# A change to a kernel

A Trainium2 kernel in raw Bass. Each change is traced through the code before it is run; then its result is given, and at the end why.

## The inputs

From the reference program:

~~~python
kernel_name = 'mk_vit_tower_postln_d1_tok_img1024_r4_62faad'
~~~

The reference program's inputs, by name, type and shape:

~~~text
x: float32 [64, 3, 96, 96]
L0_tok_g1: float32 [768]
L0_tok_b1: float32 [768]
L0_tok_W_mlp: float32 [768, 256]
L0_tok_b_mlp: float32 [256]
L0_tok_g2: float32 [256]
L0_tok_b2: float32 [256]
L0_attn_ln0_w: float32 [256]
L0_attn_ln0_b: float32 [256]
L0_attn_ln1_w: float32 [4, 256]
L0_attn_ln1_b: float32 [4, 256]
L0_attn_ln2_w: float32 [4, 256]
L0_attn_ln2_b: float32 [4, 256]
L0_attn_time_decay: float32 [4, 256]
L0_attn_time_first: float32 [4, 256]
L0_attn_tmk: float32 [4, 256]
L0_attn_tmv: float32 [4, 256]
L0_attn_tmr: float32 [4, 256]
L0_attn_Wk: float32 [4, 256, 256]
L0_attn_Wv: float32 [4, 256, 256]
L0_attn_Wr: float32 [4, 256, 256]
L0_attn_Wo: float32 [4, 256, 256]
L0_attn_cmk: float32 [4, 256]
L0_attn_cmr: float32 [4, 256]
L0_attn_Wck: float32 [4, 1024, 256]
L0_attn_Wcv: float32 [4, 256, 1024]
L0_attn_Wcr: float32 [4, 256, 256]
L0_ffn_ln1_g: float32 [256]
L0_ffn_ln1_b: float32 [256]
L0_ffn_Wqkv: float32 [256, 768]
L0_ffn_Wproj: float32 [256, 256]
L0_ffn_ln2_g: float32 [256]
L0_ffn_ln2_b: float32 [256]
L0_ffn_Wgate: float32 [256, 8]
L0_ffn_W1: float32 [8, 256, 1024]
L0_ffn_b1: float32 [8, 1024]
L0_ffn_W2: float32 [8, 1024, 256]
L0_ffn_b2: float32 [8, 256]
~~~

## The kernel

This version passes the check below. Parts that the changes do not touch are left out, as marked.

~~~python
from contextlib import ExitStack
import concourse.bass as bass
from concourse import mybir
P = 128
D = 256
NB = D // P
IMAGES, T = 64, 36
N = IMAGES * T
CHUNKS = 4
CI = IMAGES // CHUNKS
CT = CI * T
HALF = CT // 2
TILES = [(0, 128), (128, 128), (256, 128), (384, 128), (512, 64)]
NT = len(TILES)
GROUPS = [(0, 1), (2, 3), (4,)]
LAYERS = 4
FF = 1024
FB = FF // P
PATCH = 768
KP = PATCH // P
TP = T + 1
CP = CI * TP
# ... lines 23 to 28 stand in the diff
class Made:
    def __init__(self, sem, per, steps=CHUNKS, ahead=1):
        self.sem, self.per, self.steps, self.ahead = sem, per, steps, ahead
    def at(self, step, j=None):
        layer, c = step
        j = self.per if j is None else j
        if isinstance(layer, int):
            return self.per * (self.steps * layer + c + self.ahead) + j
        return layer * (self.steps * self.per) + (self.per * (c + self.ahead) + j)
def later(step, k):
    return step[0], step[1] + k
def bass_vit_tower(nc, t, out):
    with ExitStack() as ctx:
        def sb(name, shape, dt=F32):
            return ctx.enter_context(nc.sbuf_tensor(name, shape, dt))
        X = sb("X", [P, CHUNKS * NT, D])
        H0 = sb("H0", [P, CHUNKS * NT, D])
        ident = sb("ident", [P, P])
        half_neg = sb("half_neg", [P, 8])
# ... lines 48 to 55 left out
def tokenizer(nc, t, X, H0, ident, half_neg):
    EPS_TOK, EPS_0 = -1e-05, 1e-05
    with ExitStack() as ctx:
        def sb(name, shape, dt=F32):
            return ctx.enter_context(nc.sbuf_tensor("tok_" + name, shape, dt))
        sems = []
        def sem(name):
            sems.append(ctx.enter_context(nc.semaphore("tok_" + name)))
            return sems[-1]
        W = sb("W", [P, KP, D])
        ones = sb("ones", [P, P])
        b1c = sb("b1c", [P, KP, P])
        g1b1 = sb("g1b1", [P, 2, KP])
        rows = sb("rows", [P, 5, D])
# ... lines 70 to 76 stand in the diff
        Y = sb("Y", [P, NT, D])
        Z = sb("Z", [P, NT, D])
        Z0 = sb("Z0", [P, NT, D])
        Z1 = sb("Z1", [P, NT, D])
        psY = ctx.enter_context(nc.psum_tensor("tok_psY", [P, NT, 512], F32))
        psC = ctx.enter_context(nc.psum_tensor("tok_psC", [P, 2, 512], F32))
        w_in = sem("w_in")
        p_in = [sem("p_in0"), sem("p_in1")]
        const = sem("const")
        carrier = sem("carrier")
        diag0 = sem("diag0")
        w_scaled = sem("w_scaled")
        col_mean = sem("col_mean")
        w_ready = sem("w_ready")
# ... lines 91 to 98 stand in the diff
        h0_scaled = sem("h0_scaled")
        h0_made = sem("h0_made")
        h0_mv = sem("h0_mv")
        z0_made = sem("z0_made")
# ... lines 103 to 108 stand in the diff
                nc.sync.dma_start(W[:], t["W_mlp"]).then_inc(w_in, 16)
                nc.sync.dma_start(g1b1[:], t["g1b1"]).then_inc(w_in, 16)
                nc.sync.dma_start(rows[:], t["rows"]).then_inc(w_in, 16)
                with nc.sync.Fori(0, CHUNKS // pair) as n:
                    for c in range(pair):
                        sp.wait_ge(y_ready, n * (pair * NT) + 1)
                        sp.sem_inc(carrier, 1)
                        sp.wait_ge(patch_mv, n * pair + 1)
                        nc.sync.dma_start(pT[c][:], t["patchesT"][bass.ds(n * pair + c, 1)]
                                          .rearrange("a p k n -> p (a k) n")).then_inc(p_in[c], 16)
                        src = t["patches"][bass.ds(n * pair + c, 1)].rearrange("a n f -> (a n) f")
                        nc.sync.dma_start(pR[c][:, 0:4, :], src[0:512, :].rearrange("(i p) f -> p i f", p=P)
                                          ).then_inc(p_in[c], 16)
                        nc.sync.dma_start(pR[c][0:64, 4, :], src[512:576, :]).then_inc(p_in[c], 16)
            @block.gpsimd
            def _(pool):
                pool.sem_inc(x_made, 1)
                nc.gpsimd.memset(ones[:], 1.0).then_inc(const, 1)
                nc.gpsimd.memset(half_neg[:], -0.5).then_inc(const, 1)
                nc.gpsimd.memset(ident[:], 0.0).then_inc(diag0, 1)
                nc.gpsimd.memset(mv[:], 1.0).then_inc(const, 1)
                pool.wait_ge(diag0, 1)
                nc.gpsimd.affine_select(out=ident[:], in_=ident[:], compare_op=ALU.not_equal, fill=1.0, base=0,
# ... lines 132 to 142 stand in the diff
                        nc.gpsimd.tensor_tensor(mid(i, r), src(i, r), rows[0:r, row, :], ALU.mult).then_inc(scaled, 1)
                    for i, (_, r) in enumerate(TILES):
# ... lines 145 to 160 stand in the diff
                dve.sem_inc(y_made, 1)
                dve.wait_ge(w_in, 48)
                dve.wait_ge(const, 4)
                for k in range(KP):
                    nc.vector.tensor_scalar(b1c[:, k, :], ones[:], g1b1[:, 1, k:k + 1], None, ALU.mult).then_inc(d, 1)
                dve.wait_ge(col_mean, 1)
                nc.vector.tensor_tensor(bias[:], psC[:, 1, 0:D], rows[:, 0, :], ALU.add).then_inc(d, 1)
                for k in range(KP):
                    nc.vector.tensor_scalar(W[:, k, :], W[:, k, :], g1b1[:, 0, k:k + 1], None, ALU.mult).then_inc(w_scaled, 1)
# ... lines 170 to 172 left out
                for k in range(KP):
                    nc.vector.tensor_tensor(W[:, k, :], W[:, k, :], Y[:, 0, :], ALU.subtract).then_inc(w_ready, 1)
                def statistics(n, c, k, src, ready, done, base):
                    for i, (_, r) in enumerate(TILES):
                        dve.wait_ge(ready, n * (pair * NT) + (c * NT + i + 1 + (ready is y_made)))
                        a = nc.vector.bn_stats(st[0:r, i, 0, :], src(i, r))
                    a.then_inc(d, 1)
                    dve.wait_ge(d, base)
                    dve.sem_inc(carrier, 1)
                    for i, (_, r) in enumerate(TILES):
# ... lines 183 to 221 stand in the diff
                pe.wait_ge(w_in, 48)
                pe.wait_ge(d, KP)
                for k in range(KP):
                    a = nc.tensor.matmul(psC[:, 1, 0:D], b1c[:, k, :], W[:, k, :], start=(k == 0), stop=(k == KP - 1))
                a.then_inc(col_mean, 1)
                pe.wait_ge(w_scaled, KP)
                for k in range(KP):
                    a = nc.tensor.matmul(psC[:, 0, 0:D], ones[:], W[:, k, :], start=(k == 0), stop=(k == KP - 1))
# ... lines 230 to 245 left out
def rwkv(nc, t, X, ident, half_neg):
    EPS = 1e-05
    with ExitStack() as ctx:
        def sb(name, shape, dt=F32):
            return ctx.enter_context(nc.sbuf_tensor("rw_" + name, shape, dt))
        def psum(name, shape):
            return ctx.enter_context(nc.psum_tensor("rw_" + name, shape, F32))
        def sem(name):
            return ctx.enter_context(nc.semaphore("rw_" + name))
        def made(name, per, ahead=1):
            return Made(sem(name), per, ahead=ahead)
# ... lines 257 to 272 left out
        vr = sb("vr", [P, 2, NT])
# ... lines 274 to 282 left out
        K = sb("K", [P, NB, CP])
        V = sb("V", [P, NB, CP])
        R = sb("R", [P, NB, CP])
# ... lines 286 to 288 left out
        E = sb("E", [P, 3, NB, CP])
        EV = sb("EV", [P, NB, CP])
# ... lines 291 to 298 left out
        ps_t = psum("ps_t", [P, 2, 512])
        ps_tok = psum("ps_tok", [P, 2, 512])
        pk_in = sem("pk_in")
        carrier = sem("carrier")
        pk_made = sem("pk_made")
        zeroed = sem("zeroed")
# ... lines 305 to 359 left out
        def credit(eng, *sems):
            for s in sems:
                eng.sem_inc(s.sem, s.ahead * s.per)
# ... lines 363 to 372 left out
        with nc.Block() as block:
            @block.sync
            def _(sp):
# ... lines 376 to 386 left out
                with nc.sync.Fori(0, LAYERS - 1) as l:
                    sp.wait_ge(a_ready.sem, a_ready.at((l, 3)))
                    sp.sem_inc(carrier, 1)
                    load(Wa.rearrange("p s b n -> p (s b n)"), "Wkvr", l + 1, wa_in)
                    sp.wait_ge(wo_ready.sem, wo_ready.at((l, 3)))
                    load(flat(Wo), "Wo", l + 1, wo_in)
                    sp.wait_ge(ck_ready.sem, ck_ready.at((l, 3)))
                    load(flat(Wck), "Wck", l + 1, wck_in)
                    sp.wait_ge(cr_ready.sem, cr_ready.at((l, 3)))
                    load(flat(Wcr), "Wcr", l + 1, wcr_in)
                    sp.wait_ge(cv_ready.sem, cv_ready.at((l, 3)))
# ... lines 398 to 407 stand in the diff
                pool.wait_ge(zeroed, 7)
                nc.gpsimd.memset(reset[:].rearrange("p (n t) -> p n t", t=TP)[:, :, 0:1], 2 * NEVER).then_inc(zeroed, 1)
                credit(pool, ve1, ve2, rs1_made, rs2_made, sigmoid, gated, res2)
                def root(mv, vr_, rs_, stats, ve, done, step):
                    pool.wait_ge(stats.sem, stats.at(step))
                    pool.sem_inc(carrier, 1)
                    nc.gpsimd.tensor_scalar(vr_, mv[:, :, 1], 1.0, EPS, ALU.mult, ALU.add).then_inc(ve.sem, 1)
                    pool.wait_ge(ve.sem, ve.at(step))
                    nc.gpsimd.tensor_tensor(rs_, vr_, half_neg[:, 0:NT], ALU.pow).then_inc(done.sem, 1)
                norm1 = lambda s: root(mv1, vr[:, 0, :], rs1[:], mv1_made, ve1, rs1_made, s)
                norm2 = lambda s: root(mv2, vr[:, 1, :], rs2[:], mv2_made, ve2, rs2_made, s)
                def step(s):
                    norm2(s)
                    if has(s, 2):
                        norm1(later(s, 2))
                    residual2(s)
                def residual2(s):
                    for q, tiles in enumerate(GROUPS):
                        r = TILES[tiles[0]][1]
                        of = slice(tiles[0], tiles[-1] + 1)
# ... lines 428 to 431 left out
                    for q, tiles in enumerate(GROUPS):
                        r = TILES[tiles[0]][1]
                        of = slice(tiles[0], tiles[-1] + 1)
# ... lines 435 to 448 left out
            def _(pe):
                credit(pe, t1_ready, t2_ready, a_ready, wo_ready, ck_ready, cr_ready, cv_ready)
                wait = lambda m, s, j=None: pe.wait_ge(m.sem, m.at(s, j))
                def transposes(xn, made_, ready, bank, free, s):
                    for q, tiles in enumerate(GROUPS):
                        wait(made_, s, tiles[-1] + 1)
                        free(q)
                        if TILES[tiles[0]][1] < P:
                            pe.sem_inc(carrier, 1)
                        dst = ps_t[:, bank(q), :]
                        width = sum(TILES[i][1] for i in tiles)
                        for i in tiles:
                            r = TILES[i][1]
                            at = TILES[i][0] - TILES[tiles[0]][0]
                            for b in range(NB):
                                a = nc.tensor.transpose(dst[:, b * width + at:b * width + at + r],
                                                        xn[0:r, i, b * P:(b + 1) * P], ident[0:r, 0:r])
                        a.then_inc(ready.sem, 1)
# ... lines 467 to 549 left out
                def step(s):
                    weights(wo_in, s)
                    output(s)
                    if has(s, 1):
                        weights(wa_in, later(s, 1))
                        keys(later(s, 1), range(4), later(s, -1))
                    t2(s)
                    if has(s, 1):
                        keys(later(s, 1), (4, 5), None)
                    if has(s, 2):
                        t1(later(s, 2))
                    weights(wck_in, s)
                    channel_keys(s)
                    weights(wcr_in, s)
                    channel_gate(s)
                    weights(wcv_in, s)
                    channel_values(s)
# ... lines 567 to 576 left out
            def _(act):
# ... lines 578 to 584 left out
                def evict(ready, h, par, par_copied, out_, bank, s, layer):
                    act.wait_ge(par_copied, layer + 1)
                    for q, tiles in enumerate(GROUPS):
                        width = sum(TILES[i][1] for i in tiles)
                        first = TILES[tiles[0]][0]
# ... lines 590 to 650 left out
                def step(s):
                    if has(s, 1):
                        keys(later(s, 1), range(4))
                    t2(s)
                    if has(s, 1):
                        keys(later(s, 1), (4, 5))
                    if has(s, 2):
                        t1(later(s, 2))
                    channel_keys(s, (0, 1))
                    if has(s, 1):
                        exponentials(later(s, 1), 0)
                    channel_keys(s, (2, 3))
                    if has(s, 1):
                        exponentials(later(s, 1), 1)
# ... lines 665 to 671 stand in the diff
                exponentials((0, 0), 0)
                exponentials((0, 0), 1)
                with nc.scalar.Fori(0, LAYERS - 1) as l:
                    for c in range(CHUNKS):
                        step((l, c))
                for c in range(CHUNKS):
                    step((LAYERS - 1, c))
            @block.vector
            def _(dve):
                credit(dve, res1, st1, st2, mv1_made, mv2_made, xn1_made, xn2_made, dh1, dh2, mixa, mixb, pp_made,
                       ex_made, ev_made, bb_made, aa_made, n1_made, n2_made, nu_made, c1_made, den_made, inv_made,
# ... lines 683 to 689 stand in the diff
                nc.vector.tensor_scalar(pk[:, :, CMK:CMR + 1, :], pk[:, :, CMK:CMR + 1, :], -1.0, None, ALU.add
                                        ).then_inc(pk_made, 1)
                dve.wait_ge(pk_made, 4)
                def tile(s, i):
                    return s[1] % CHUNKS * NT + i
                def statistics(s, bs, st_, mv, mv_made, ready):
                    for i, (_, r) in enumerate(TILES):
                        ready(i)
                        a = nc.vector.bn_stats(bs[0:r, i, :], X[0:r, tile(s, i), :])
                    a.then_inc(st_.sem, 1)
                    wait(st_, s)
                    dve.sem_inc(carrier, 1)
                    for i, (_, r) in enumerate(TILES):
                        a = nc.vector.bn_aggr(mv[0:r, i, :], bs[0:r, i, :])
                    a.then_inc(mv_made.sem, 1)
# ... lines 705 to 711 left out
                def statistics1(s):
                    def ready(i):
                        if i == 0 and not (isinstance(s[0], int) and CHUNKS * s[0] + s[1] < CHUNKS):
                            wait(res2, later(s, -CHUNKS))
                    statistics(s, bs1, st1, mv1, mv1_made, ready)
                def statistics2(s):
                    statistics(s, bs2, st2, mv2, mv2_made, lambda i: wait(res1, s, i + 1))
                norm1 = lambda s: normalise(s, mv1, mv1_made, rs1, rs1_made, xn1, xn1_made, t1_ready)
# ... lines 720 to 726 left out
                def differences(s, h, out_, done):
# ... lines 728 to 730 left out
                    first = lambda x: x[:, :, :].rearrange("p b (n t) -> p (b n) t", t=T)[:, :, 0:1]
# ... lines 732 to 738 left out
                def mix_a(s):
# ... lines 740 to 764 left out
                def scan(s, between=lambda: None):
# ... lines 766 to 809 left out
                    nc.vector.tensor_tensor(ys[:, :, :].rearrange("p b (n t) -> p (b n) t", t=T), tok2(K), tok2(BB),
                                            ALU.mult).then_inc(ys_made.sem, 1)
                def step(s):
                    residual1(s)
                    statistics2(s)
                    if has(s, 2):
                        statistics1(later(s, 2))
                    norm2(s)
                    if has(s, 2):
                        norm1(later(s, 2))
# ... lines 820 to 830 stand in the diff
                for c in range(CHUNKS):
                    step((LAYERS - 1, c))
def attention(nc, t, X, H0, H2, LG, exp_in, ident, half_neg):
# ... lines 834 to 845 left out
    with ExitStack() as ctx:
        def sb(name, shape, dt=F32):
            return ctx.enter_context(nc.sbuf_tensor("at_" + name, shape, dt))
        def psum(name, shape, dt=F32):
            return ctx.enter_context(nc.psum_tensor("at_" + name, shape, dt))
        def made(name, per):
            return Made(ctx.enter_context(nc.semaphore("at_" + name)), per, 1)
        def sem(name):
            return ctx.enter_context(nc.semaphore("at_" + name))
# ... lines 855 to 866 left out
        st = sb("st", [P, 3, NT, 6])
        mv = sb("mv", [P, 3, NT, 2])
        vr = sb("vr", [P, 3, NT])
        rs = sb("rs", [P, 3, NT])
        S = sb("S", [P, NT, D])
# ... lines 872 to 902 left out
        carrier = sem("carrier")
# ... lines 904 to 907 left out
        h0_made = made("h0_made", NT)
# ... lines 909 to 915 left out
        x_made = made("x_made", NT)
# ... lines 917 to 940 left out
        def credit(eng, *sems):
            for s in sems:
                eng.sem_inc(s.sem, s.per)
        combos = [(x, b, h) for x in range(2) for b in range(NB) for h in range(2)]
        SLOTS = {3: (0,), 4: (1,), 5: (2,), 6: (3,), 7: (4,), 8: (5,), 9: (6,), 10: (7,)}
        def tile(s, i):
            if isinstance(s[0], int):
                return slice((s[0] + s[1]) * NT + i, (s[0] + s[1]) * NT + i + 1)
            return bass.ds(s[0] * NT + (s[1] * NT + i), 1)
        def chunks(eng, front, first_pair, body):
            front((0, 0))
            first_pair((0, 0))
            with eng.Fori(0, CHUNKS - 1) as n:
                body((n, 0), (n, 1))
            body((CHUNKS - 1, 0), None)
# ... lines 956 to 1034 left out
                def transposes(xn, made_, ready, free, s):
                    for q, tiles in enumerate(GROUPS):
                        wait(made_, s, tiles[-1] + 1)
                        free(q)
                        if TILES[tiles[0]][1] < P:
                            pe.sem_inc(carrier, 1)
                        width = sum(TILES[i][1] for i in tiles)
                        for i in tiles:
                            r = TILES[i][1]
                            at = TILES[i][0] - TILES[tiles[0]][0]
                            for b in range(NB):
                                a = nc.tensor.transpose(ps_a[:, q % 2, b * width + at:b * width + at + r],
                                                        xn[0:r, i, b * P:(b + 1) * P], ident[0:r, 0:r])
                        a.then_inc(ready.sem, 1)
# ... lines 1049 to 1415 left out
def experts(nc, t, X, H0, H2, LG, exp_in, exp_out, out):
    EPS = 1e-05
    E = 8
# ... lines 1419 to 1421 left out
    with ExitStack() as ctx:
        def sb(name, shape, dt=F32):
            return ctx.enter_context(nc.sbuf_tensor("ex_" + name, shape, dt))
        def sem(name):
            return ctx.enter_context(nc.semaphore("ex_" + name))
# ... lines 1427 to 1444 left out
        before = sb("before", [P, E, TT], BF16)
# ... lines 1446 to 1539 left out
        S = sb("S", [P, TT, D])
        st = sb("st", [P, TT, 6])
        mv = sb("mv", [P, TT, 2])
        vr = sb("vr", [P, TT])
        rs = sb("rs", [P, TT])
# ... lines 1545 to 1551 left out
        y_made = sem("y_made")
        stored = sem("stored")
        ones_in = sem("ones_in")
        with nc.Block() as block:
# ... lines 1556 to 1579 left out
            def _(dve):
                V = nc.vector
# ... lines 1582 to 1615 left out
def expert_products(nc, t, exp_in, exp_out):
    E = 8
    TURN = 2
    with ExitStack() as ctx:
        def sb(name, shape, dt=F32):
            return ctx.enter_context(nc.sbuf_tensor("ep_" + name, shape, dt))
        def psum(name, shape, dt=F32):
            return ctx.enter_context(nc.psum_tensor("ep_" + name, shape, dt))
        def made(name, per):
            return Made(ctx.enter_context(nc.semaphore("ep_" + name)), per, TURN, TURN)
        ident = sb("ident", [P, P])
        W1 = sb("W1", [P, TURN, NB, FF])
        W2 = sb("W2", [P, TURN, FB, D])
# ... lines 1629 to 1636 stand in the diff
        ps_y = psum("ps_y", [P, 2, 512])
        diag = ctx.enter_context(nc.semaphore("ep_diag"))
        carrier = ctx.enter_context(nc.semaphore("ep_carrier"))
        w1_in = [ctx.enter_context(nc.semaphore(f"ep_w1_in{c}")) for c in range(TURN)]
        w2_in = [ctx.enter_context(nc.semaphore(f"ep_w2_in{c}")) for c in range(TURN)]
        x_in = [ctx.enter_context(nc.semaphore(f"ep_x_in{c}")) for c in range(TURN)]
# ... lines 1643 to 1650 stand in the diff
            for s in sems:
                eng.sem_inc(s.sem, s.ahead * s.per)
        with nc.Block() as block:
            @block.sync
            def _(sp):
                wait = lambda m, s, j=None: sp.wait_ge(m.sem, m.at(s, j))
                def load(c, e):
                    one = (lambda v: v[e:e + 1]) if isinstance(e, int) else (lambda v: v[bass.ds(e, 1)])
                    rows = one(exp_in[0:E * CT, :].rearrange("(e r) d -> e r d", e=E))
                    nc.sync.dma_start(xr[:, c, 0:4, :], rows[:, 0:4 * P, :].rearrange("e (i p) d -> p (e i) d", p=P)
# ... lines 1661 to 1676 left out
                with nc.sync.Fori(0, E // TURN - 1) as n:
                    for c in range(TURN):
                        store(c, (n, c), n * TURN + c)
                        load(c, n * TURN + (TURN + c))
                for c in range(TURN):
                    store(c, (E // TURN - 1, c), E - TURN + c)
                for c in range(TURN):
                    sp.wait_ge(y_stored[c], 32 + 32 * E // TURN)
            @block.gpsimd
            def _(pool):
                nc.gpsimd.memset(ident[:], 0.0).then_inc(diag, 1)
# ... lines 1688 to 1765 stand in the diff
    E, TT = 8, CHUNKS * NT
    valid = np.array([[p < TILES[i % NT][1] for i in range(TT)] for p in range(P)])
    carry = np.ones((P, E, TT), np.float32)
# ... lines 1769 to 1823 left out
~~~

## The check

Each version is built for the chip and then run in the instruction-level simulator with its race detector on. The run must end, and the outputs must be finite and agree with the reference within bounds. A version can fail by a data race, a semaphore race, a deadlock, NaN or inf, wrong values, a read of memory that it has not written, or a refusal by the build. The simulator fills memory that was never written with NaN and refuses most reads of bytes that still belong to an earlier tile.

## Change 1, to the kernel above

~~~diff
--- before.py
+++ after.py
@@ -23,6 +23,7 @@
 NEVER = -1e38
 F32 = mybir.dt.float32
 BF16 = mybir.dt.bfloat16
+F16 = mybir.dt.float16
 ALU = mybir.AluOpType
 ACT = mybir.ActivationFunctionType
 AX = mybir.AxisListType
@@ -70,7 +71,8 @@
         bias = sb("bias", [P, D])
         pT = [sb(f"pT{i}", [P, KP, CT]) for i in range(2)]
         pR = [sb(f"pR{i}", [P, NT, PATCH]) for i in range(2)]
-        st = sb("st", [P, NT, 2, 6])
+        st0 = sb("st0", [P, NT, 2, 6])
+        st = sb("st", [P, NT, 1, 6])
         mv = sb("mv", [P, 3, NT, 2])
         vr = sb("vr", [P, 3, NT])
         rs = sb("rs", [P, 3, NT])
@@ -91,8 +93,9 @@
         y_ready = sem("y_ready")
         patch_mv = sem("patch_mv")
         d = sem("d")
-        rstd = sem("rstd")
-        var_eps = sem("var_eps")
+        patch_st = sem("patch_st")
+        rstd = [sem(f"rstd{k}") for k in range(3)]
+        var_eps = [sem(f"var_eps{k}") for k in range(3)]
         y_made = sem("y_made")
         y_mv = sem("y_mv")
         z_made = sem("z_made")
@@ -103,6 +106,15 @@
         x_scaled = sem("x_scaled")
         x_made = sem("x_made")
         pair = 2
+        def tile(n, c, i):
+            at = (c * NT + i) + n * (pair * NT)
+            return slice(at, at + 1) if isinstance(n, int) else bass.ds(n * (pair * NT) + (c * NT + i), 1)
+        def chunks(eng, chunk):
+            with eng.Fori(0, CHUNKS // pair - 1) as n:
+                for c in range(pair):
+                    chunk(n, c, False)
+            for c in range(pair):
+                chunk(CHUNKS // pair - 1, c, c == pair - 1)
         with nc.Block() as block:
             @block.sync
             def _(sp):
@@ -132,11 +144,12 @@
                                         pattern=[[-1, P]], channel_multiplier=1).then_inc(const, 1)
                 pool.wait_ge(const, 4)
                 def inverse_root(n, c, k, ready, eps):
-                    pool.wait_ge(ready, n * pair + (c + 1 + (ready is patch_mv)))
+                    count = n * pair + (c + 1)
+                    pool.wait_ge(ready, count + (ready is patch_mv))
                     pool.sem_inc(carrier, 1)
-                    nc.gpsimd.tensor_scalar(vr[:, k, :], mv[:, k, :, 1], 1.0, eps, ALU.mult, ALU.add).then_inc(var_eps, 1)
-                    pool.wait_ge(var_eps, n * (3 * pair) + (3 * c + k + 1))
-                    nc.gpsimd.tensor_tensor(rs[:, k, :], vr[:, k, :], half_neg[:, 0:NT], ALU.pow).then_inc(rstd, 1)
+                    nc.gpsimd.tensor_scalar(vr[:, k, :], mv[:, k, :, 1], 1.0, eps, ALU.mult, ALU.add).then_inc(var_eps[k], 1)
+                    pool.wait_ge(var_eps[k], count)
+                    nc.gpsimd.tensor_tensor(rs[:, k, :], vr[:, k, :], half_neg[:, 0:NT], ALU.pow).then_inc(rstd[k], 1)
                 def affine(n, c, made, src, mid, dst, scaled, done, row):
                     for i, (_, r) in enumerate(TILES):
                         pool.wait_ge(made, n * (pair * NT) + (c * NT + i + 1))
@@ -145,16 +158,17 @@
                         pool.wait_ge(scaled, n * (pair * NT) + (c * NT + i + 1))
                         nc.gpsimd.tensor_tensor(dst(i, r), mid(i, r), rows[0:r, row + 1, :], ALU.add).then_inc(done, 1)
                 pool.wait_ge(w_in, 48)
-                with nc.gpsimd.Fori(0, CHUNKS // pair) as n:
-                    for c in range(pair):
-                        tile_of = lambda i: bass.ds(n * (pair * NT) + (c * NT + i), 1)
-                        inverse_root(n, c, 0, patch_mv, EPS_TOK)
-                        inverse_root(n, c, 1, y_mv, EPS_TOK)
-                        affine(n, c, z_made, lambda i, r: Z[0:r, i:i + 1, :], lambda i, r: Z0[0:r, i:i + 1, :],
-                               lambda i, r: H0[0:r, tile_of(i), :], h0_scaled, h0_made, 1)
-                        inverse_root(n, c, 2, h0_mv, EPS_0)
-                        affine(n, c, z0_made, lambda i, r: Z1[0:r, i:i + 1, :], lambda i, r: Z1[0:r, i:i + 1, :],
-                               lambda i, r: X[0:r, tile_of(i), :], x_scaled, x_made, 3)
+                def chunk(n, c, last):
+                    inverse_root(n, c, 1, y_mv, EPS_TOK)
+                    affine(n, c, z_made, lambda i, r: Z[0:r, i:i + 1, :], lambda i, r: Z0[0:r, i:i + 1, :],
+                           lambda i, r: H0[0:r, tile(n, c, i), :], h0_scaled, h0_made, 1)
+                    if not last:
+                        inverse_root(n, c + 1, 0, patch_mv, EPS_TOK)
+                    inverse_root(n, c, 2, h0_mv, EPS_0)
+                    affine(n, c, z0_made, lambda i, r: Z1[0:r, i:i + 1, :], lambda i, r: Z1[0:r, i:i + 1, :],
+                           lambda i, r: X[0:r, tile(n, c, i), :], x_scaled, x_made, 3)
+                inverse_root(0, 0, 0, patch_mv, EPS_TOK)
+                chunks(nc.gpsimd, chunk)
             @block.vector
             def _(dve):
                 dve.sem_inc(patch_mv, 1)
@@ -183,39 +197,43 @@
                         a = nc.vector.bn_aggr(mv[0:r, k, i, :], st[0:r, i, 0, :])
                     a.then_inc(done, 1)
                 first = KP + 2
-                per = 3
-                with nc.vector.Fori(0, CHUNKS // pair) as n:
-                    for c in range(pair):
-                        at = lambda j: n * (pair * per) + (first + c * per + j)
-                        dve.wait_ge(p_in[c], n * 48 + 48)
-                        for i, (_, r) in enumerate(TILES):
-                            for h in range(2):
-                                a = nc.vector.bn_stats(st[0:r, i, h, :], pR[c][0:r, i, h * (PATCH // 2):(h + 1) * (PATCH // 2)])
-                        a.then_inc(d, 1)
-                        dve.wait_ge(d, at(1))
-                        dve.sem_inc(carrier, 1)
-                        for i, (_, r) in enumerate(TILES):
-                            a = nc.vector.bn_aggr(mv[0:r, 0, i, :], st[0:r, i, :, :])
-                        a.then_inc(patch_mv, 1)
-                        dve.wait_ge(rstd, n * (3 * pair) + (3 * c + 1))
-                        for i, (_, r) in enumerate(TILES):
-                            dve.wait_ge(y_ready, n * (pair * NT) + (c * NT + i + 2))
-                            nc.vector.scalar_tensor_tensor(out=Y[0:r, i, :], in0=psY[0:r, i, 0:D], scalar=rs[0:r, 0, i:i + 1],
-                                                           in1=bias[0:r, :], op0=ALU.mult, op1=ALU.add).then_inc(y_made, 1)
-                        statistics(n, c, 1, lambda i, r: Y[0:r, i, :], y_made, y_mv, at(2))
-                        dve.wait_ge(rstd, n * (3 * pair) + (3 * c + 2))
-                        dve.wait_ge(y_mv, n * pair + (c + 1))
-                        for i, (_, r) in enumerate(TILES):
-                            nc.vector.tensor_scalar(Z[0:r, i, :], Y[0:r, i, :], mv[0:r, 1, i, 0:1], rs[0:r, 1, i:i + 1],
-                                                    ALU.subtract, ALU.mult).then_inc(z_made, 1)
-                        tile_of = lambda i: bass.ds(n * (pair * NT) + (c * NT + i), 1)
-                        statistics(n, c, 2, lambda i, r: H0[0:r, tile_of(i), :], h0_made, h0_mv, at(3))
-                        dve.wait_ge(rstd, n * (3 * pair) + (3 * c + 3))
-                        dve.wait_ge(h0_mv, n * pair + (c + 1))
-                        dve.wait_ge(x_made, n * (pair * NT) + (c * NT + 1))
-                        for i, (_, r) in enumerate(TILES):
-                            nc.vector.tensor_scalar(Z1[0:r, i:i + 1, :], H0[0:r, tile_of(i), :], mv[0:r, 2, i, 0:1],
-                                                    rs[0:r, 2, i:i + 1], ALU.subtract, ALU.mult).then_inc(z0_made, 1)
+                per = 2
+                at = lambda n, c, j: n * (pair * per) + (first + c * per + j)
+                def patch_statistics(n, c):
+                    half = c % pair
+                    dve.wait_ge(p_in[half], n * 48 + 48 * (1 + c // pair))
+                    for i, (_, r) in enumerate(TILES):
+                        for h in range(2):
+                            a = nc.vector.bn_stats(st0[0:r, i, h, :], pR[half][0:r, i, h * (PATCH // 2):(h + 1) * (PATCH // 2)])
+                    a.then_inc(patch_st, 1)
+                    dve.wait_ge(patch_st, n * pair + (c + 1))
+                    dve.sem_inc(carrier, 1)
+                    for i, (_, r) in enumerate(TILES):
+                        a = nc.vector.bn_aggr(mv[0:r, 0, i, :], st0[0:r, i, :, :])
+                    a.then_inc(patch_mv, 1)
+                def chunk(n, c, last):
+                    dve.wait_ge(rstd[0], n * pair + (c + 1))
+                    for i, (_, r) in enumerate(TILES):
+                        dve.wait_ge(y_ready, n * (pair * NT) + (c * NT + i + 2))
+                        nc.vector.scalar_tensor_tensor(out=Y[0:r, i, :], in0=psY[0:r, i, 0:D], scalar=rs[0:r, 0, i:i + 1],
+                                                       in1=bias[0:r, :], op0=ALU.mult, op1=ALU.add).then_inc(y_made, 1)
+                    statistics(n, c, 1, lambda i, r: Y[0:r, i, :], y_made, y_mv, at(n, c, 1))
+                    dve.wait_ge(rstd[1], n * pair + (c + 1))
+                    dve.wait_ge(y_mv, n * pair + (c + 1))
+                    for i, (_, r) in enumerate(TILES):
+                        nc.vector.tensor_scalar(Z[0:r, i, :], Y[0:r, i, :], mv[0:r, 1, i, 0:1], rs[0:r, 1, i:i + 1],
+                                                ALU.subtract, ALU.mult).then_inc(z_made, 1)
+                    if not last:
+                        patch_statistics(n, c + 1)
+                    statistics(n, c, 2, lambda i, r: H0[0:r, tile(n, c, i), :], h0_made, h0_mv, at(n, c, 2))
+                    dve.wait_ge(rstd[2], n * pair + (c + 1))
+                    dve.wait_ge(h0_mv, n * pair + (c + 1))
+                    dve.wait_ge(x_made, n * (pair * NT) + (c * NT + 1))
+                    for i, (_, r) in enumerate(TILES):
+                        nc.vector.tensor_scalar(Z1[0:r, i:i + 1, :], H0[0:r, tile(n, c, i), :], mv[0:r, 2, i, 0:1],
+                                                rs[0:r, 2, i:i + 1], ALU.subtract, ALU.mult).then_inc(z0_made, 1)
+                patch_statistics(0, 0)
+                chunks(nc.vector, chunk)
             @block.tensor
             def _(pe):
                 pe.sem_inc(y_ready, 1)
@@ -398,10 +416,11 @@
                     load(flat(Wcv), "Wcv", l + 1, wcv_in)
             @block.gpsimd
             def _(pool):
-                for b in (K, V, E, EV, R):
-                    nc.gpsimd.memset(b[:], 0.0).then_inc(zeroed, 1)
-                pool.wait_ge(zeroed, 5)
-                nc.gpsimd.memset(K[:].rearrange("p b (n t) -> p (b n) t", t=TP)[:, :, 0:1], NEVER).then_inc(zeroed, 1)
+                resets = lambda buf: buf.rearrange("p b (n t) -> p (b n) t", t=TP)[:, :, 0:1]
+                nc.gpsimd.memset(resets(K[:]), NEVER).then_inc(zeroed, 1)
+                nc.gpsimd.memset(resets(EV[:]), 0.0).then_inc(zeroed, 1)
+                for e in range(2):
+                    nc.gpsimd.memset(resets(E[:, e]), 0.0).then_inc(zeroed, 1)
                 nc.gpsimd.memset(reset[:], 0.0).then_inc(zeroed, 1)
                 nc.gpsimd.memset(mv1[:], 1.0).then_inc(zeroed, 1)
                 nc.gpsimd.memset(mv2[:], 1.0).then_inc(zeroed, 1)
@@ -665,7 +684,7 @@
                     channel_keys(s, (4, 5, 6, 7))
                     channel_gate(s)
                     channel_values(s)
-                act.wait_ge(zeroed, 10)
+                act.wait_ge(zeroed, 8)
                 t1((0, 0))
                 keys((0, 0), range(6))
                 t1((0, 1))
@@ -683,7 +702,7 @@
                        yr_made, ys_made)
                 wait = lambda m, s, j=None: dve.wait_ge(m.sem, m.at(s, j))
                 dve.wait_ge(pk_made, 1)
-                dve.wait_ge(zeroed, 10)
+                dve.wait_ge(zeroed, 8)
                 nc.vector.tensor_scalar(pk[:, :, DECAY, :], pk[:, :, DECAY, :], -1.0, None, ALU.mult).then_inc(pk_made, 1)
                 nc.vector.tensor_scalar(pk[:, :, TMK:TMR + 1, :], pk[:, :, TMK:TMR + 1, :], -1.0, None, ALU.add
                                         ).then_inc(pk_made, 1)
@@ -820,11 +839,12 @@
                     mix_b(s)
                     if has(s, 1):
                         scan(later(s, 1), (lambda: mix_a(later(s, 2))) if has(s, 2) else (lambda: None))
-                for c in range(2):
-                    statistics1((0, c))
-                    norm1((0, c))
-                    mix_a((0, c))
-                scan((0, 0))
+                statistics1((0, 0))
+                norm1((0, 0))
+                statistics1((0, 1))
+                mix_a((0, 0))
+                norm1((0, 1))
+                scan((0, 0), lambda: mix_a((0, 1)))
                 with nc.vector.Fori(0, LAYERS - 1) as l:
                     for c in range(CHUNKS):
                         step((l, c))
@@ -1629,8 +1649,11 @@
         b1 = sb("b1", [P, TURN, FB])
         b2 = sb("b2", [P, TURN, D])
         xr = sb("xr", [P, TURN, NT, D])
-        xT = sb("xT", [P, TURN, NB, CT])
-        hid = sb("hid", [P, FB, CT])
+        W1s = sb("W1s", [P, TURN, 2, NB, FF], F16)
+        W2s = sb("W2s", [P, TURN, 2, FB, D], F16)
+        xT = sb("xT", [P, TURN, 2, NB, CT], F16)
+        hid = sb("hid", [P, 2, CT])
+        hids = sb("hids", [P, 2, FB, CT], F16)
         y = sb("y", [P, TURN, NT, D])
         ps_h = psum("ps_h", [P, 4, 512])
         ps_t = psum("ps_t", [P, 2, 512])
@@ -1643,8 +1666,13 @@
         t_ready = made("t_ready", len(GROUPS))
         h_ready = made("h_ready", FB)
         y_ready = made("y_ready", NT)
+        t_high = made("t_high", 2 * len(GROUPS))
         t_out = made("t_out", 2 * len(GROUPS))
+        w1_high, w1_out, w2_high, w2_out = (made(x, 1) for x in ("w1_high", "w1_out", "w2_high", "w2_out"))
+        h_gelu = made("h_gelu", FB)
+        h_high = made("h_high", FB)
         h_out = made("h_out", FB)
+        PASSES = ((0, 0), (0, 1), (1, 0))
         y_out = made("y_out", NT)
         y_stored = [ctx.enter_context(nc.semaphore(f"ep_y_stored{c}")) for c in range(TURN)]
         def credit(eng, *sems):
@@ -1688,78 +1716,137 @@
                 pool.wait_ge(diag, 1)
                 nc.gpsimd.affine_select(out=ident[:], in_=ident[:], compare_op=ALU.not_equal, fill=1.0, base=0,
                                         pattern=[[-1, P]], channel_multiplier=1).then_inc(diag, 1)
+            def turns(eng, step):
+                with eng.Fori(0, E // TURN - 1) as n:
+                    for c in range(TURN):
+                        step((n, c), (n, c + 1))
+                for c in range(TURN):
+                    step((E // TURN - 1, c), (E // TURN - 1, c + 1) if c < TURN - 1 else None)
+            def loads(s):
+                return s[0] * 32 + 32 * (1 + s[1] // TURN)
             @block.tensor
             def _(pe):
                 wait = lambda m, s, j=None: pe.wait_ge(m.sem, m.at(s, j))
                 credit(pe, t_ready, h_ready, y_ready)
                 pe.wait_ge(diag, 2)
-                with nc.tensor.Fori(0, E // TURN) as n:
-                    for c in range(TURN):
-                        s = (n, c)
-                        pe.wait_ge(x_in[c], n * 32 + 32)
-                        for q, tiles in enumerate(GROUPS):
-                            wait(t_out, s, 2 * q - 2) if q == 2 else wait(t_out, later(s, -1))
-                            if TILES[tiles[0]][1] < P:
-                                pe.sem_inc(carrier, 1)
-                            width = sum(TILES[i][1] for i in tiles)
-                            for i in tiles:
-                                r = TILES[i][1]
-                                at = TILES[i][0] - TILES[tiles[0]][0]
+                def transposes(s):
+                    c = s[1] % TURN
+                    pe.wait_ge(x_in[c], loads(s))
+                    for q, tiles in enumerate(GROUPS):
+                        wait(t_out, s, 2 * q - 2) if q == 2 else wait(t_out, later(s, -1))
+                        if TILES[tiles[0]][1] < P:
+                            pe.sem_inc(carrier, 1)
+                        width = sum(TILES[i][1] for i in tiles)
+                        for i in tiles:
+                            r = TILES[i][1]
+                            at = TILES[i][0] - TILES[tiles[0]][0]
+                            for b in range(NB):
+                                a = nc.tensor.transpose(ps_t[:, q % 2, b * width + at:b * width + at + r],
+                                                        xr[0:r, c, i, b * P:(b + 1) * P], ident[0:r, 0:r])
+                        a.then_inc(t_ready.sem, 1)
+                def step(s, nxt):
+                    c = s[1]
+                    wait(t_out, s)
+                    wait(w1_out, s)
+                    for m in range(FB):
+                        wait(h_high, s, m - 1) if m >= 2 else wait(h_high, later(s, -1))
+                        for h in range(2):
+                            for k, (w, x) in enumerate(PASSES):
                                 for b in range(NB):
-                                    a = nc.tensor.transpose(ps_t[:, q % 2, b * width + at:b * width + at + r],
-                                                            xr[0:r, c, i, b * P:(b + 1) * P], ident[0:r, 0:r])
-                            a.then_inc(t_ready.sem, 1)
-                        pe.wait_ge(w1_in[c], n * 32 + 32)
-                        wait(t_out, s)
-                        for m in range(FB):
-                            wait(h_out, s, m - 1) if m >= 2 else wait(h_out, later(s, -1))
-                            for h in range(2):
-                                for b in range(NB):
-                                    a = nc.tensor.matmul(ps_h[:, 2 * (m % 2) + h, 0:HALF], W1[:, c, b, m * P:(m + 1) * P],
-                                                         xT[:, c, b, h * HALF:(h + 1) * HALF], start=(b == 0), stop=(b == NB - 1))
-                            a.then_inc(h_ready.sem, 1)
-                        pe.wait_ge(w2_in[c], n * 32 + 32)
-                        wait(h_out, s)
-                        for i, (first, r) in enumerate(TILES):
-                            wait(y_out, s, i - 1) if i >= 2 else wait(y_out, later(s, -1))
+                                    a = nc.tensor.matmul(ps_h[:, 2 * (m % 2) + h, 0:HALF], W1s[:, c, w, b, m * P:(m + 1) * P],
+                                                         xT[:, c, x, b, h * HALF:(h + 1) * HALF],
+                                                         start=(k == b == 0), stop=(k == 2 and b == NB - 1))
+                        a.then_inc(h_ready.sem, 1)
+                    if nxt:
+                        transposes(nxt)
+                    wait(w2_out, s)
+                    wait(h_out, s)
+                    for i, (first, r) in enumerate(TILES):
+                        wait(y_out, s, i - 1) if i >= 2 else wait(y_out, later(s, -1))
+                        for k, (x, w) in enumerate(PASSES):
                             for m in range(FB):
-                                a = nc.tensor.matmul(ps_y[0:r, i % 2, 0:D], hid[:, m, first:first + r], W2[:, c, m, :],
-                                                     start=(m == 0), stop=(m == FB - 1))
-                            a.then_inc(y_ready.sem, 1)
+                                a = nc.tensor.matmul(ps_y[0:r, i % 2, 0:D], hids[:, x, m, first:first + r], W2s[:, c, w, m, :],
+                                                     start=(k == m == 0), stop=(k == 2 and m == FB - 1))
+                        a.then_inc(y_ready.sem, 1)
+                transposes((0, 0))
+                turns(nc.tensor, step)
             @block.scalar
             def _(act):
                 wait = lambda m, s, j=None: act.wait_ge(m.sem, m.at(s, j))
-                credit(act, h_out)
-                with nc.scalar.Fori(0, E // TURN) as n:
-                    for c in range(TURN):
-                        s = (n, c)
-                        for m in range(FB):
-                            wait(h_ready, s, m + 1)
-                            if m == 0:
-                                wait(y_ready, later(s, -1))
-                            nc.scalar.activation(hid[:, m, :].rearrange("p (h n) -> p h n", h=2),
-                                                 ps_h[:, 2 * (m % 2):2 * (m % 2) + 2, 0:HALF], ACT.Gelu,
-                                                 bias=b1[:, c, m:m + 1]).then_inc(h_out.sem, 1)
+                credit(act, t_high, w1_high, w2_high, h_gelu, h_high)
+                def high_parts(s):
+                    c = s[1] % TURN
+                    wait(h_ready, later(s, -TURN))
+                    for q, tiles in enumerate(GROUPS):
+                        width = sum(TILES[i][1] for i in tiles)
+                        first = TILES[tiles[0]][0]
+                        wait(t_ready, s, q + 1)
+                        for b in range(NB):
+                            nc.scalar.activation(xT[:, c, 0, b, first:first + width], ps_t[:, q % 2, b * width:(b + 1) * width],
+                                                 ACT.Copy).then_inc(t_high.sem, 1)
+                    act.wait_ge(w1_in[c], loads(s))
+                    nc.scalar.activation(W1s[:, c, 0], W1[:, c], ACT.Copy).then_inc(w1_high.sem, 1)
+                    act.wait_ge(w2_in[c], loads(s))
+                    wait(y_ready, later(s, -TURN))
+                    nc.scalar.activation(W2s[:, c, 0], W2[:, c], ACT.Copy).then_inc(w2_high.sem, 1)
+                def step(s, nxt):
+                    for m in range(FB):
+                        wait(h_ready, s, m + 1)
+                        wait(h_out, s, m - 1) if m >= 2 else wait(h_out, later(s, -1))
+                        nc.scalar.activation(hid[:, m % 2, :].rearrange("p (h n) -> p h n", h=2),
+                                             ps_h[:, 2 * (m % 2):2 * (m % 2) + 2, 0:HALF], ACT.Gelu,
+                                             bias=b1[:, s[1], m:m + 1]).then_inc(h_gelu.sem, 1)
+                        wait(h_gelu, s, m + 1)
+                        if m == 0:
+                            wait(y_ready, later(s, -1))
+                        nc.scalar.activation(hids[:, 0, m, :], hid[:, m % 2, :], ACT.Copy).then_inc(h_high.sem, 1)
+                    if nxt:
+                        high_parts(nxt)
+                high_parts((0, 0))
+                turns(nc.scalar, step)
             @block.vector
             def _(dve):
                 wait = lambda m, s, j=None: dve.wait_ge(m.sem, m.at(s, j))
-                credit(dve, t_out, y_out)
-                with nc.vector.Fori(0, E // TURN) as n:
-                    for c in range(TURN):
-                        s = (n, c)
-                        wait(h_ready, later(s, -TURN))
-                        for q, tiles in enumerate(GROUPS):
-                            width = sum(TILES[i][1] for i in tiles)
-                            first = TILES[tiles[0]][0]
-                            wait(t_ready, s, q + 1)
-                            for b in range(NB):
-                                nc.vector.tensor_copy(xT[:, c, b, first:first + width], ps_t[:, q % 2, b * width:(b + 1) * width]
-                                                      ).then_inc(t_out.sem, 1)
-                        dve.wait_ge(y_stored[c], n * 32 + 32)
-                        for i, (_, r) in enumerate(TILES):
-                            wait(y_ready, s, i + 1)
-                            nc.vector.tensor_tensor(y[0:r, c, i, :], ps_y[0:r, i % 2, 0:D], b2[0:r, c, :], ALU.add
-                                                    ).then_inc(y_out.sem, 1)
+                credit(dve, t_out, w1_out, w2_out, h_out, y_out)
+                def low_rows(s):
+                    c = s[1] % TURN
+                    for q, tiles in enumerate(GROUPS):
+                        width = sum(TILES[i][1] for i in tiles)
+                        first = TILES[tiles[0]][0]
+                        wait(t_high, s, 2 * q + 2)
+                        for b in range(NB):
+                            of = slice(first, first + width)
+                            nc.vector.tensor_tensor(xT[:, c, 1, b, of], ps_t[:, q % 2, b * width:(b + 1) * width],
+                                                    xT[:, c, 0, b, of], ALU.subtract).then_inc(t_out.sem, 1)
+                def low_weights(s, W, Ws, high, out_):
+                    c = s[1] % TURN
+                    wait(high, s)
+                    nc.vector.tensor_tensor(Ws[:, c, 1], W[:, c], Ws[:, c, 0], ALU.subtract).then_inc(out_.sem, 1)
+                def result(s, i):
+                    c, r = s[1], TILES[i][1]
+                    wait(y_ready, s, i + 1)
+                    nc.vector.tensor_tensor(y[0:r, c, i, :], ps_y[0:r, i % 2, 0:D], b2[0:r, c, :], ALU.add).then_inc(y_out.sem, 1)
+                def step(s, nxt):
+                    for m in range(FB):
+                        wait(h_high, s, m + 1)
+                        nc.vector.tensor_tensor(hids[:, 1, m, :], hid[:, m % 2, :], hids[:, 0, m, :], ALU.subtract
+                                                ).then_inc(h_out.sem, 1)
+                    if nxt:
+                        low_rows(nxt)
+                    dve.wait_ge(y_stored[s[1]], s[0] * 32 + 32)
+                    result(s, 0)
+                    if nxt:
+                        low_weights(nxt, W1, W1s, w1_high, w1_out)
+                    result(s, 1)
+                    result(s, 2)
+                    if nxt:
+                        low_weights(nxt, W2, W2s, w2_high, w2_out)
+                    result(s, 3)
+                    result(s, 4)
+                low_rows((0, 0))
+                low_weights((0, 0), W1, W1s, w1_high, w1_out)
+                low_weights((0, 0), W2, W2s, w2_high, w2_out)
+                turns(nc.vector, step)
 def expert_arrays(a):
     import numpy as np
     F = "L0_ffn_"
~~~

### Trace

1. The diff in order.
- `F16` is a new dtype name.
- Tokenizer buffers: `st0` [P,5,2,6] is new and `st` shrinks to [P,5,1,6].
- Tokenizer semaphores: `patch_st` is new; `rstd` and `var_eps` become lists of three.
- Helpers `tile` and `chunks`: one Fori trip, then two unrolled chunks with n=1.
- Pool `inverse_root` counts per k, and its chunk body asks for the next chunk's patch root early.
- DVE gets `patch_statistics`, run one chunk ahead; `per` goes from 3 to 2.
- rwkv Pool: five whole-buffer memsets become four memsets of reset columns; waits on `zeroed` go from 10 to 8.
- rwkv DVE prologue: `statistics1((0,1))` moves before `mix_a((0,0))`, and `mix_a((0,1))` moves into the scan.
- expert_products: `W1s`, `W2s`, `xT`, `hids` in F16, a two-slot `hid`, seven new semaphores, three-pass matmuls, and all compute loops rewritten with lookahead.

2. Does `d` still count right? Before the chunks come 6 increments from b1c and 1 from bias. The unchanged `first = KP + 2` = 8 includes one more, in left-out lines 170-172. Each chunk now adds two (Y and H0 statistics). `at(0,0,1)`=9, `at(0,0,2)`=10, `at(0,1,1)`=11, `at(1,0,1)`=13. Patch statistics moved to `patch_st`, waited at 1, 2, 3, 4. The counts agree.

3. Patch lookahead at the pair edge. In `chunk(0,1)`, `patch_statistics(0,2)` has half=0 and waits `p_in[0]` >= 96. SP's second trip waits `y_ready` >= 11 and `patch_mv` >= 3. DVE has just passed `y_ready` >= 0+5+4+2 = 11, and `patch_mv` is 1 (credit) + 2. So the load is issued, with both pR halves read and both pT consumed. In the last trip, `patch_statistics(1,1)` waits `p_in[1]` >= 96, and `last` stops a fifth. No cycle here.

4. Could early patch statistics overwrite `mv[:,0]` or `rs[:,0]` in use? DVE waited `rstd[0]` for chunk c, which follows Pool's read of mv through `var_eps[0]`. Pool rewrites `rs[:,0]` only after `patch_mv` for c+1. DVE issued that after its `scalar_tensor_tensor` reads, and those were completed by the `y_made` waits in `statistics`. Pool wait: chunk 2 has count 3, plus 1, so 4; `patch_mv` then stands at 1+3. Closed.

5. Pool and DVE order in a chunk. Pool: root1, H0 affine, root0 of c+1, root2, X affine. DVE: Y, stats1, Z, patch c+1, stats2, Z1. Root0 waits for patch c+1, which waits only for DMA. Stats2 waits `h0_made`, which Pool issued before root0. There is no circular wait. `Z1` remains guarded by `x_made` (credit 1), and `st` is reused in order on DVE after a completed aggregate.

6. Index forms. `at = (c * NT + i) + n * (pair * NT)` is evaluated before the `isinstance(n, int)` test, so for a register n an int would be added on the left of an expression; `count + (ready is patch_mv)` adds a bool. Whether the builder accepts these is not printed, and the Trainium skill does not say. This stays a small build risk. For n=1 the slices run 10..19, inside 20.

7. rwkv `zeroed`: K, EV, E[0], E[1] give 4, then reset, mv1, mv2 give 7. `pool.wait_ge(zeroed, 7)` covers the reset memset before its strided rewrite, which makes 8. ACT and DVE wait 8. All match.

8. Who now writes column 0 of each 37-column group in V, R and E[:,2]? Nobody printed. The printed result line uses `tok2(K), tok2(BB)`, token columns only. The kept resets are what a scan needs: NEVER for the maximum, zero for the two factors and for EV. A full-width read of V, R or E[:,2] would meet unwritten bytes, but lines 766-809 and the evictions are left out, so this is left open.

9. rwkv prologue. `statistics1((0,1))` rewrites mv1 after `norm1((0,0))`, which read it and had waited for rs1, hence for Pool's read. rs1 is rewritten only after the new `mv1_made`. `norm1((0,1))` still follows the first normalisation and its transpose wait. ACT has `t1((0,1))` before `exponentials((0,0), 0)`, so `mix_a((0,1))` in the scan has its input, as the steady `scan(later(s,1), mix_a(later(s,2)))` does. No deadlock appears in the printed part.

10. Expert space: 512+16384+16384+64+2048+10240+16384+16384+9216+4608+18432+10240 = 120896 bytes. With X and H0 at 20480 each and similar outer buffers, this is well below about 208 KiB. PSUM is 4+2+2 = 8 banks.

11. Expert counts. `Made` has ahead 2. First waits: `h_high` at (0,-1) = 16, credit 16; `t_out` = 12, credit 12; `t_high` for q=0 = 14, credit 12 plus two copies; `w1_out` at (0,0) = 3, credit 2 plus one; `y_out` = 10, credit 10; `h_ready` at (0,-2) = 8, met by credit. Loads: (n,2) wants 32n+64, slot 0's second load. SP issues it after `store(0,(n,0))`, which step (n,0) completes. The last pair gives 128, after four loads. Every wait is reachable.

12. PSUM sharing of `ps_t`. ACT copies both b of group q, then DVE waits `t_high` at 2q+2 before reading that bank. ACT meanwhile reads the other bank. PE writes q=2 into bank 0 only after `t_out` shows DVE done with q=0, and the next q=0 and q=1 wait for all of the previous `t_out`. `ps_h`: m>=2 waits `h_high` m-1, which follows the Gelu of m-2. `ps_y` pairs are guarded by `y_out` i-1. Engines stay in separate banks.

13. SBUF reuse. Gelu m writes `hid[m%2]` after `h_out` shows DVE finished m-2. The ACT Copy reads it after its own `h_gelu` wait, which the Trainium skill's VectorE page calls for in warning of stale ScalarE same-engine results. `hids` is single: at m=0 ACT waits for all of the previous `y_ready`, and DVE's low writes follow `h_high`. `W1s`/`xT` slots are rewritten after `h_ready` of s-2, `W2s` after `y_ready` of s-2. The DMA that replaces W1, W2, xr follows the store's wait for y, which implies `w1_out`, `w2_out` and the transposes. The store and load bodies are partly left out, but `load` takes no step and follows `store`.

14. Lookahead deadlock. PE transposes(nxt) q=2 needs DVE `low_rows(nxt)`, which follows `h_out` for s and waits `t_high` from ACT's `high_parts(nxt)`. ACT `high_parts(nxt)` waits `y_ready` of s-1, already past. DVE's `low_weights(nxt, W1)` between results needs only ACT. PE y tile 2 waits result 0, which DVE issues first. In the last step nxt is None. It drains.

15. Arithmetic and legality. Passes are high·high, high·low, low·high in both products; `start` is true only at k=0 and the first block, `stop` at k=2 and the last, one group per bank. F16 operands write fp32 PSUM, and narrow outputs all land in SBUF. An fp16 pair keeps about 22 bits; the dropped low·low term is tiny. Shapes agree: W1s[:, c, 1] is [P,2,1024], W2s[:, c, 1] is [P,8,256].

16. Weighing: no fault is certain. First among the possible ones is an unseen read of V, R or E[:,2] reset columns, then a builder objection to the index form. The riskiest visible new access is the double read of `ps_t`, closed by `wait(t_high, s, 2 * q + 2)` and PE's `wait(t_out, s, 2 * q - 2)`. The forecast is that this version passes.

Verdict before the run: it passes the check (chance of passing: 77 in 100).

### Result

The version passed the check.

## Why change 1 passed

A near version failed with a data race:

~~~text
PsumBankConflict: PSUM bank conflict (core 0): DVE READ(ep_ps_t) and the earlier Activation READ(ep_ps_t) both use PSUM bank 4, partitions 0-31, and nothing orders them: the earlier instruction is Activation instruction #1128 and engine DVE is only synchronized with Activation instructions through #1127.
Prior Instruction I-9523 : ACT Activation out=[dt.float16@ep_xT_set+576:[[4608, 128], [1, 256]]] in=[dt.float32@ep_ps_t_set+256:[[1024, 128], [1, 256]], 0, 1, 0] func=ActivationFunctionType.Copy  update:S[ep_t_high]++1
[cut]
~~~

From that version to this one:

~~~diff
--- before.py
+++ after.py
@@ -1814,6 +1814,6 @@
                         width = sum(TILES[i][1] for i in tiles)
                         first = TILES[tiles[0]][0]
+                        wait(t_high, s, 2 * q + 2)
                         for b in range(NB):
-                            wait(t_high, s, 2 * q + b + 1)
                             of = slice(first, first + width)
                             nc.vector.tensor_tensor(xT[:, c, 1, b, of], ps_t[:, q % 2, b * width:(b + 1) * width],
~~~

The easiest place to break is `ps_t`, because two engines now read each transposed group. ACT makes the high halves with two copies per group, each adding one to `t_high`, and DVE subtracts from the same bank. `wait(t_high, s, 2 * q + 2)` stands before the `b` loop, so both ACT reads of the bank are complete before DVE's first read.

The near version waited `2 * q + b + 1` inside the loop. For q=0, b=0 that orders DVE only after ACT's b=0 copy. The message names the b=1 copy: input `ep_ps_t_set+256`, output `ep_xT_set+576`, ACT #1128, with DVE synchronised only through #1127. The DVE read is thus likely the b=0 subtract. It takes other columns, but both blocks are in bank 4.

The deciding rule is in the message and in the PSUM page: two engines on one bank and quadrant must be ordered, read against read included. PE closes the reuse: `wait(t_out, s, 2 * q - 2)` for q=2 and `wait(t_out, later(s, -1))` for the other groups.

On a chip. No chip run of this version is shown, and a pass in the simulator leaves that open.

The trace in hindsight. Step 12 decided it, naming the `2q+2` wait as keeping ACT and DVE apart.

Step 1 is false: "five whole-buffer memsets become four memsets" omits the removed K reset memset, so six become four, as its own 10 to 8 requires.

Step 5 is false: "waits only for DMA". `patch_statistics` also waits `patch_st`, raised by its own `bn_stats`; still no cycle.

The pass clears this kernel of step 6's build risk and settles step 8's doubt about unwritten reset columns, as far as the simulator goes. Step 8 rested on left-out lines; steps 9 and 13 did in part.

To carry over. When a second engine starts reading a PSUM tile, count its wait by bank and quadrant: it must cover every access by the other engine to that bank and quadrant that is not itself ordered after the second engine's, even reads of other columns.
